# Two-layer graph attention block with residual add and layer normalisation

A Trainium2 kernel in raw Bass, and a series of changes to it. Each change is traced through the code, then its result is given.

Each engine runs its own instruction stream through `run_steps`: ten unrolled steps, a hardware loop of `BODY` = 16 steps per trip, and an unrolled tail. Step t works on several tiles at once, from the mask of tile t + 1 (lag −1) and the projection of tile t (lag 0) to the normalised output of tile t − 6. The tensor engine forms products and transposes in PSUM, the scalar engine does exponentials and copies, the vector engine does masks, maxima and statistics, GpSimd does the low parts and the attention scaling, and the sync engine loads and stores tile pairs. The SBUF buffers of per-tile data have two, four or eight slots indexed by the tile number. Counted semaphores, mostly one increment per tile, order every write before its readers and every slot's readers before its next write.

## The inputs

The reference program's inputs, by name, type and shape:

~~~text
x: float32 [64, 128, 256]
adj: int32 [64, 128, 128]
L0_gnn_W1: float32 [256, 512]
L0_gnn_att_src1: float32 [4, 128]
L0_gnn_att_dst1: float32 [4, 128]
L0_gnn_b1: float32 [512]
L0_gnn_W2: float32 [512, 256]
L0_gnn_att_src2: float32 [1, 256]
L0_gnn_att_dst2: float32 [1, 256]
L0_gnn_b2: float32 [256]
~~~

## The kernel

This version passes the check below.

~~~python
from contextlib import ExitStack
import concourse.bass as bass
from concourse import mybir
P = 128
ALU = mybir.AluOpType
ACT = mybir.ActivationFunctionType
AX = mybir.AxisListType
F32 = mybir.dt.float32
F32R = mybir.dt.float32r
BF16 = mybir.dt.bfloat16
I32 = mybir.dt.int32
NEG_SLOPE = 0.2
LN_EPS = 1e-5
MASKED = -(2.0 ** 100)
def gat_block_program(nc, x, xT, adj, W1, W1T, att1_cols, b1, W2, att2_b2, out):
    PAIRS, N, PAIR, D = x.shape
    B = PAIRS * PAIR
    F, H, _ = att1_cols.shape
    HF = H * F
    DO = W2.shape[1]
    assert N == P and F == P and D % P == 0 and DO == D
    KC = D // P
    HG = 2
    HH = H // HG
    GW = HH * F + 2 * HH
    NS = 2 * H
    SPLIT = 3
    Q = 32
    assert SPLIT * H <= Q
    W2C = DO + 2
    RING = 8
    BODY = 2 * RING
    EARLY = H - 1
    LAST = 6
    ctx = ExitStack()
    with ctx:
        def sb(name, shape, dt=F32):
            return ctx.enter_context(nc.sbuf_tensor(name, shape, dt))
        def psum(name, shape, dt=F32):
            return ctx.enter_context(nc.psum_tensor(name, shape, dt))
        def sem(name):
            return ctx.enter_context(nc.semaphore(name))
        w1 = sb("w1", [P, KC, HG, HH * F])
        w1_hi = sb("w1_hi", [P, KC, HG, GW], F32R)
        w1_lo = sb("w1_lo", [P, KC, HG, GW], F32R)
        w1T = sb("w1T", [P, H, KC, P])
        w2 = sb("w2", [P, H, W2C])
        w2_hi = sb("w2_hi", [P, H, W2C], F32R)
        w2_lo = sb("w2_lo", [P, H, W2C], F32R)
        bias1 = sb("bias1", [P, HG, HH * F])
        bias2 = sb("bias2", [P, W2C])
        att1 = sb("att1", [P, H, 2])
        b1_all = sb("b1_all", [P, HG, HH * F])
        att2_all = sb("att2_all", [P, 3, DO])
        prod2 = sb("prod2", [P, 2, H, DO])
        ones_r = sb("ones_r", [P, P], F32R)
        ones = sb("ones", [P, P])
        ident = sb("ident", [P, P])
        ident_bf = sb("ident_bf", [P, P], BF16)
        mask_ident = sb("mask_ident", [P, H, P], BF16)
        edge_limit = sb("edge_limit", [P, P])
        part_of = sb("part_of", [2 * Q, H])
        any_part = sb("any_part", [Q, 1])
        src_of = sb("src_of", [Q, H, P], BF16)
        minus_half = sb("minus_half", [P, 1])
        ln_eps = sb("ln_eps", [P, 1])
        zeros = sb("zeros", [P, NS])
        minus_one = sb("minus_one", [P, 1])
        x_sb = sb("x_sb", [P, RING, D])
        xT_sb = sb("xT_sb", [P, RING, KC, P])
        adj_sb = sb("adj_sb", [P, RING, P], I32)
        no_edge = sb("no_edge", [P, RING, P], BF16)
        xT_hi = sb("xT_hi", [P, 2, KC, P], F32R)
        xT_lo = sb("xT_lo", [P, 2, KC, P], F32R)
        xl = sb("xl", [P, 4, HG, GW])
        parts = sb("parts", [P, 2, P // Q, Q], BF16)
        rest = sb("rest", [P, 2, NS])
        src_rows = sb("src_rows", [Q, 2, P], BF16)
        pair_left = sb("pair_left", [2 * Q, 2, P], BF16)
        pair_right = sb("pair_right", [2 * Q, 2, H, P], BF16)
        pos1 = sb("pos1", [P, 2, H, P])
        neg_lrelu1 = sb("neg_lrelu1", [P, 2, H, P])
        negmax1 = sb("negmax1", [P, 2, H])
        prob1 = sb("prob1", [P, 2, H, P])
        den1 = sb("den1", [P, 2, H])
        rden1 = sb("rden1", [P, 2, H])
        attn1 = sb("attn1", [P, 2, H, P])
        attn1T = sb("attn1T", [P, 2, H, P])
        expu = sb("expu", [P, 2, H, P])
        hT = sb("hT", [P, 2, H, P])
        hT_hi = sb("hT_hi", [P, 2, H, P], F32R)
        hT_lo = sb("hT_lo", [P, 2, H, P], F32R)
        xl2 = sb("xl2", [P, 2, W2C])
        score2 = sb("score2", [P, 2, P])
        lrelu2 = sb("lrelu2", [P, 2, P])
        negmax2 = sb("negmax2", [P, 2])
        prob2 = sb("prob2", [P, 2, P])
        den2 = sb("den2", [P, 2])
        rden2 = sb("rden2", [P, 2])
        prob2T = sb("prob2T", [P, 2, P])
        resid = sb("resid", [P, 2, D])
        stats = sb("stats", [P, 2, 6])
        meanvar = sb("meanvar", [P, 2, 2])
        vareps = sb("vareps", [P, 2])
        rstd = sb("rstd", [P, 2])
        y_sb = sb("y_sb", [P, 4, D])
        ps_small = psum("ps_small", [P, 512])
        ps_xl = psum("ps_xl", [P, HG, 512])
        ps_z1 = psum("ps_z1", [P, H, P])
        ps_pT = psum("ps_pT", [P, H, P])
        ps_u = psum("ps_u", [P, H, P])
        ps_xl2 = psum("ps_xl2", [P, 512])
        ps_l2 = psum("ps_l2", [P, 512])
        ps_z2 = ps_small[:, 0:P]
        ps_rows = ps_small[:, 0:P].bitcast(BF16)[:, 0:P]
        ps_p2T = ps_l2[:, 0:P]
        ps_u2 = ps_l2[:, 0:DO]
        ps_w1_scores = ps_l2[:, 0:KC * NS].rearrange("p (c j n) -> p c j n", c=KC, j=HG)
        w1_in = sem("w1_in")
        w1T_in = sem("w1T_in")
        b1_in = sem("b1_in")
        w2_in = sem("w2_in")
        consts_ready = sem("consts_ready")
        mask_ident_ready = sem("mask_ident_ready")
        w1_hi_ready = sem("w1_hi_ready")
        w1_ready = sem("w1_ready")
        w1_scores_made = sem("w1_scores_made")
        w2_scores_ready = sem("w2_scores_ready")
        w2_hi_ready = sem("w2_hi_ready")
        w2_ready = sem("w2_ready")
        colsum_made = sem("colsum_made")
        bias2_ready = sem("bias2_ready")
        setup_step = sem("setup_step")
        x_in = [sem(f"x_in{k}") for k in range(RING // PAIR)]
        xT_in = [sem(f"xT_in{k}") for k in range(RING // PAIR)]
        adj_in = [sem(f"adj_in{k}") for k in range(RING // PAIR)]
        y_out = [sem(f"y_out{k}") for k in range(2)]
        xl_made = sem("xl_made")
        rows_made = sem("rows_made")
        z1_made = sem("z1_made")
        pT_made = sem("pT_made")
        u_made = sem("u_made")
        xl2_made = sem("xl2_made")
        z2_made = sem("z2_made")
        p2T_made = sem("p2T_made")
        u2_made = sem("u2_made")
        pos1_done = sem("pos1_done")
        prob1_done = sem("prob1_done")
        attn1T_done = sem("attn1T_done")
        rows_done = sem("rows_done")
        expu_done = sem("expu_done")
        h_hi_done = sem("h_hi_done")
        score2_done = sem("score2_done")
        prob2_done = sem("prob2_done")
        prob2T_done = sem("prob2T_done")
        mask_done = sem("mask_done")
        x_hi_done = sem("x_hi_done")
        scores_done = sem("scores_done")
        xl_done = sem("xl_done")
        src_pairs_done = sem("src_pairs_done")
        lrelu2_done = sem("lrelu2_done")
        max1_done = sem("max1_done")
        rden1_done = sem("rden1_done")
        hT_done = sem("hT_done")
        xl2_done = sem("xl2_done")
        max2_done = sem("max2_done")
        rden2_done = sem("rden2_done")
        resid_done = sem("resid_done")
        stats_done = sem("stats_done")
        meanvar_done = sem("meanvar_done")
        y_done = sem("y_done")
        rest_done = sem("rest_done")
        mid_done = sem("mid_done")
        parts_done = sem("parts_done")
        attn1_done = sem("attn1_done")
        x_lo_done = sem("x_lo_done")
        h_lo_done = sem("h_lo_done")
        vareps_done = sem("vareps_done")
        rstd_done = sem("rstd_done")
        STEPS = B + LAST
        LOOP0 = LAST + 4
        LOOPS = (B - 2 * PAIR - LOOP0) // BODY
        LOOP1 = LOOP0 + LOOPS * BODY
        def run_steps(eng, step):
            for t in range(LOOP0):
                step(0, t)
            with eng.Fori(0, LOOPS, 1) as i:
                for k in range(LOOP0, LOOP0 + BODY):
                    step(i, k)
            for t in range(LOOP1, STEPS):
                step(0, t)
        def live(t, lag):
            return not isinstance(t, int) or 0 <= t - lag < B
        def begun(t, lag):
            return not isinstance(t, int) or t >= lag
        block = ctx.enter_context(nc.Block())
        @block.sync
        def _(sp):
            def pair_of(ap, q):
                if isinstance(q, int):
                    return ap[q]
                return ap[bass.ds(q, 1)].rearrange("q n k d -> (q n) k d")
            def load_xT(q, k):
                slot = k % (RING // PAIR)
                if k * PAIR >= RING:
                    sp.wait_ge(x_lo_done, q * PAIR + PAIR - RING)
                sp.dma_start(xT_sb[:, slot * PAIR:slot * PAIR + PAIR].rearrange("p g c n -> p g (c n)"),
                             pair_of(xT, q)).then_inc(xT_in[slot], 16)
            def load_adj(q, k):
                slot = k % (RING // PAIR)
                if k * PAIR >= RING:
                    sp.wait_ge(mask_done, q * PAIR + PAIR - RING)
                sp.dma_start(adj_sb[:, slot * PAIR:slot * PAIR + PAIR, :], pair_of(adj, q)).then_inc(adj_in[slot], 16)
            def load_x(q, k):
                slot = k % (RING // PAIR)
                if k * PAIR >= RING:
                    sp.wait_ge(resid_done, q * PAIR + PAIR - RING)
                sp.dma_start(x_sb[:, slot * PAIR:slot * PAIR + PAIR, :], pair_of(x, q)).then_inc(x_in[slot], 16)
            def step(i, k):
                t = BODY * i + k
                q = BODY // PAIR * i
                if k % PAIR == 0 and live(t, -2 * PAIR):
                    load_xT(q + k // PAIR + 2, k // PAIR + 2)
                    load_adj(q + k // PAIR + 2, k // PAIR + 2)
                if k % PAIR == 0 and live(t, 0):
                    load_x(q + k // PAIR, k // PAIR)
                if (k - LAST) % PAIR == PAIR - 1 and live(t, LAST):
                    slot = (k - LAST) // PAIR % 2
                    sp.wait_ge(y_done, t - LAST + 1)
                    sp.dma_start(pair_of(out, q + (k - LAST) // PAIR),
                                 y_sb[:, slot * PAIR:slot * PAIR + PAIR, :]).then_inc(y_out[slot], 16)
            sp.dma_start(w1T[:].rearrange("p h c k -> p (h c k)"), W1T).then_inc(w1T_in, 16)
            load_xT(0, 0)
            load_adj(0, 0)
            sp.dma_start(w2[:, :, 0:DO], W2.rearrange("(h p) n -> p h n", p=P)).then_inc(w2_in, 16)
            load_xT(1, 1)
            load_adj(1, 1)
            run_steps(sp, step)
            for s in y_out:
                sp.wait_ge(s, 16 * (PAIRS // 2))
        @block.gpsimd
        def _(pool):
            nc.gpsimd.memset(ones[:], 1.0).then_inc(consts_ready, 1)
            nc.gpsimd.memset(edge_limit[:], 0.0).then_inc(consts_ready, 1)
            pool.wait_ge(consts_ready, 2)
            nc.gpsimd.affine_select(out=ident[:], in_=ones[:], compare_op=ALU.is_equal, fill=0.0, base=0,
                                    pattern=[[-1, P]], channel_multiplier=1).then_inc(consts_ready, 1)
            nc.gpsimd.affine_select(out=edge_limit[:], in_=edge_limit[:], compare_op=ALU.not_equal, fill=-3e38, base=0,
                                    pattern=[[-1, P]], channel_multiplier=1).then_inc(consts_ready, 1)
            nc.gpsimd.memset(minus_half[:], -0.5).then_inc(consts_ready, 1)
            nc.gpsimd.memset(minus_one[:], -1.0).then_inc(consts_ready, 1)
            nc.gpsimd.memset(ln_eps[:], LN_EPS).then_inc(consts_ready, 1)
            nc.gpsimd.memset(zeros[:], 0.0).then_inc(consts_ready, 1)
            nc.gpsimd.memset(parts[:], 0.0).then_inc(consts_ready, 1)
            pool.wait_ge(consts_ready, 9)
            pool.wait_ge(w1_hi_ready, 1)
            nc.gpsimd.tensor_tensor(w1_lo[:, KC - 1, HG - 1, 0:HH * F], w1[:, KC - 1, HG - 1],
                                    w1_hi[:, KC - 1, HG - 1, 0:HH * F].bitcast(F32), ALU.subtract).then_inc(w1_ready, 1)
            def split_x(i, k):
                t = BODY * i + k
                if begun(t, 2):
                    pool.wait_ge(xl_made, t - 1)
                pool.wait_ge(x_hi_done, t + 1)
                nc.gpsimd.tensor_tensor(xT_lo[:, k % 2], xT_sb[:, k % RING], xT_hi[:, k % 2].bitcast(F32),
                                        ALU.subtract).then_inc(x_lo_done, 1)
            def step(i, k):
                t = BODY * i + k
                if live(t, 0):
                    by_group = lambda ap: ap.rearrange("p (j s h) -> p j s h", j=HG, s=2)
                    b = k % 2
                    score = xl[:, k % 4, :, HH * F:GW].rearrange("p j (s h) -> p j s h", s=2)
                    hi, mid, lo = (parts[:, b, 0:2, p * H:(p + 1) * H].rearrange("p s (j h) -> p j s h", j=HG) for p in range(SPLIT))
                    no_shift, rst = by_group(zeros[:]), by_group(rest[:, b, :])
                    pool.wait_ge(scores_done, t + 1)
                    nc.gpsimd.tensor_tensor(rst, score, hi, ALU.subtract).then_inc(rest_done, 1)
                    pool.wait_ge(rest_done, t + 1)
                    nc.gpsimd.tensor_tensor(mid, rst, no_shift, ALU.add).then_inc(mid_done, 1)
                    pool.wait_ge(mid_done, t + 1)
                    nc.gpsimd.tensor_tensor(lo, rst, mid, ALU.subtract).then_inc(parts_done, 1)
                if live(t, 1):
                    b = (k - 1) % 2
                    pool.wait_ge(rden1_done, t)
                    if begun(t, 3):
                        pool.wait_ge(pT_made, t - 2)
                    nc.gpsimd.tensor_tensor(attn1[:, b], prob1[:, b],
                                            rden1[:, b, :].unsqueeze(2).broadcast_to([P, H, P]),
                                            ALU.mult).then_inc(attn1_done, 1)
                if live(t, -1):
                    split_x(i, k + 1)
                if t_is(t, 0):
                    pool.wait_ge(w2_hi_ready, 1)
                    layer2_low(slice(0, DO))
                    pool.wait_ge(w2_hi_ready, 2)
                    layer2_low(slice(DO, W2C))
                if live(t, 0):
                    deviation(i, k)
                    split_h(i, k)
                else:
                    split_h(i, k)
                    deviation(i, k)
            def deviation(i, k):
                t = BODY * i + k
                if live(t, 5):
                    b = (k - 5) % 2
                    pool.wait_ge(meanvar_done, t - 4)
                    nc.gpsimd.tensor_tensor(vareps[:, b:b + 1], meanvar[:, b, 1:2], ln_eps[:], ALU.add).then_inc(vareps_done, 1)
                    pool.wait_ge(vareps_done, t - 4)
                    if begun(t, 7):
                        pool.wait_ge(y_done, t - 6)
                    nc.gpsimd.tensor_tensor(rstd[:, b:b + 1], vareps[:, b:b + 1], minus_half[:],
                                            ALU.pow).then_inc(rstd_done, 1)
            def split_h(i, k):
                t = BODY * i + k
                if live(t, 2):
                    b = (k - 2) % 2
                    if begun(t, 4):
                        pool.wait_ge(xl2_made, t - 3)
                    pool.wait_ge(h_hi_done, t - 1)
                    nc.gpsimd.tensor_tensor(hT_lo[:, b], hT[:, b], hT_hi[:, b].bitcast(F32), ALU.subtract).then_inc(h_lo_done, 1)
            def layer2_low(columns):
                nc.gpsimd.tensor_tensor(w2_lo[:, :, columns], w2[:, :, columns], w2_hi[:, :, columns].bitcast(F32),
                                        ALU.subtract).then_inc(w2_ready, 1)
            split_x(0, 0)
            run_steps(pool, step)
        @block.scalar
        def _(act):
            act.dma_start(att1[:], att1_cols).then_inc(w1T_in, 16)
            act.dma_start(w1[:].rearrange("p c j n -> p c (j n)"), W1.rearrange("(c p) n -> p c n", p=P)).then_inc(w1_in, 16)
            act.dma_start(b1_all[:].rearrange("p j n -> p (j n)"), b1.partition_broadcast(P)).then_inc(b1_in, 16)
            act.dma_start(att2_all[:].rearrange("p v n -> p (v n)"),
                          att2_b2.partition_broadcast(P)).then_inc(w2_in, 16)
            act.wait_ge(consts_ready, 9)
            nc.scalar.mul(mask_ident[:], ident[:].unsqueeze(1).broadcast_to([P, H, P]), MASKED).then_inc(mask_ident_ready, 1)
            def step(i, k):
                t = BODY * i + k
                if live(t, 0):
                    b = k % 2
                    act.wait_ge(rows_made, t + 1)
                    if begun(t, 2):
                        act.wait_ge(z1_made, t - 1)
                        act.wait_ge(src_pairs_done, t - 1)
                    nc.scalar.copy(src_rows[:, b], ps_rows[0:Q]).then_inc(rows_done, 1)
                    nc.scalar.copy(pair_left[Q:2 * Q, b], ps_rows[Q:2 * Q]).then_inc(rows_done, 1)
                if live(t, 2):
                    b = (k - 2) % 2
                    act.wait_ge(u_made, t - 1)
                    if begun(t, 4):
                        act.wait_ge(hT_done, t - 3)
                    nc.scalar.activation(expu[:, b], ps_u[:, :, :], ACT.Exp, bias=minus_one[:, 0:1]).then_inc(expu_done, 1)
                if live(t, 4):
                    b = (k - 4) % 2
                    act.wait_ge(p2T_made, t - 3)
                    if begun(t, 6):
                        act.wait_ge(u2_made, t - 5)
                    nc.scalar.copy(prob2T[:, b], ps_p2T).then_inc(prob2T_done, 1)
                if live(t, 0):
                    b = k % 2
                    act.wait_ge(z1_made, t + 1)
                    if begun(t, 2):
                        act.wait_ge(max1_done, t - 1)
                    nc.scalar.activation(pos1[:, b], ps_z1[:, :, :], ACT.Relu, scale=1 / NEG_SLOPE - 1).then_inc(pos1_done, 1)
                if t_is(t, 0):
                    act.wait_ge(w2_scores_ready, 2 * H)
                    nc.scalar.copy(w2_hi[:, :, DO:W2C], w2[:, :, DO:W2C]).then_inc(w2_hi_ready, 1)
                if live(t, 2):
                    b = (k - 2) % 2
                    act.wait_ge(hT_done, t - 1)
                    if begun(t, 4):
                        act.wait_ge(xl2_made, t - 3)
                    nc.scalar.copy(hT_hi[:, b], hT[:, b]).then_inc(h_hi_done, 1)
                if live(t, 0):
                    pairs2_out(i, k)
                    attn1T_out(i, k)
                else:
                    attn1T_out(i, k)
                    pairs2_out(i, k)
                if live(t, 0):
                    b = k % 2
                    act.wait_ge(max1_done, t + 1)
                    if begun(t, 2):
                        act.wait_ge(attn1_done, t - 1)
                    for h in range(H // 2):
                        exp_head(b, h)
                if live(t, 3):
                    b = (k - 3) % 2
                    act.wait_ge(max2_done, t - 2)
                    if begun(t, 5):
                        act.wait_ge(p2T_made, t - 4)
                        act.wait_ge(rden2_done, t - 4)
                    nc.scalar.activation(prob2[:, b], lrelu2[:, b], ACT.Exp, bias=negmax2[:, b:b + 1],
                                         accum_out=den2[:, b:b + 1]).then_inc(prob2_done, 1)
                if live(t, 0):
                    for h in range(H // 2, H):
                        last = exp_head(k % 2, h)
                    last.then_inc(prob1_done, 1)
            def pairs2_out(i, k):
                t = BODY * i + k
                if live(t, 3):
                    b = (k - 3) % 2
                    act.wait_ge(z2_made, t - 2)
                    if begun(t, 5):
                        act.wait_ge(lrelu2_done, t - 4)
                    nc.scalar.activation(score2[:, b], ps_z2, ACT.Identity, bias=xl2[:, b, DO + 1:DO + 2]).then_inc(score2_done, 1)
            def attn1T_out(i, k):
                t = BODY * i + k
                if live(t, 1):
                    b = (k - 1) % 2
                    act.wait_ge(pT_made, t)
                    if begun(t, 3):
                        act.wait_ge(u_made, t - 2)
                    nc.scalar.copy(attn1T[:, b], ps_pT[:, :, :]).then_inc(attn1T_done, 1)
            def exp_head(b, h):
                return nc.scalar.activation(prob1[:, b, h], neg_lrelu1[:, b, h], ACT.Exp, scale=-1.0, bias=negmax1[:, b, h:h + 1],
                                            accum_out=den1[:, b, h:h + 1])
            act.wait_ge(w2_in, 16 * 2)
            nc.scalar.copy(w2_hi[:, :, 0:DO], w2[:, :, 0:DO]).then_inc(w2_hi_ready, 1)
            run_steps(act, step)
        @block.vector
        def _(dve):
            done = [0]
            def settle(last):
                done[0] += 1
                last.then_inc(setup_step, 1)
                dve.wait_ge(setup_step, done[0])
            def high_x(i, k):
                t = BODY * i + k
                dve.wait_ge(xT_in[k // PAIR % (RING // PAIR)], 16 * (BODY // RING * i + k // RING + 1))
                if begun(t, 2):
                    dve.wait_ge(xl_made, t - 1)
                nc.vector.tensor_copy(xT_hi[:, k % 2], xT_sb[:, k % RING]).then_inc(x_hi_done, 1)
            def layer2_scores(s):
                for h in range(H):
                    nc.vector.tensor_tensor_reduce(prod2[:, s, h], w2[:, h, 0:DO], att2_all[:, s], 1.0, 0.0, ALU.mult, ALU.add,
                                                   w2[:, h, DO + s:DO + s + 1]).then_inc(w2_scores_ready, 1)
            def layer2_bias():
                dve.wait_ge(colsum_made, 1)
                nc.vector.tensor_tensor(bias2[:, 0:DO], att2_all[:, 2], ps_xl2[:, 0:DO], ALU.subtract).then_inc(bias2_ready, 1)
                nc.vector.tensor_scalar(bias2[:, DO:W2C], ps_xl2[:, DO:W2C], -1.0, None, ALU.mult).then_inc(bias2_ready, 1)
                dve.wait_ge(bias2_ready, 2)
            def step(i, k):
                t = BODY * i + k
                if live(t, 0):
                    dve.wait_ge(xl_made, t + 1)
                    if begun(t, 4):
                        dve.wait_ge(u_made, t - 3)
                    if begun(t, 4):
                        dve.wait_ge(parts_done, t - 3)
                    if begun(t, 2):
                        dve.wait_ge(rows_made, t - 1)
                    score = ps_xl[:, :, HH * F:GW]
                    nc.vector.tensor_copy(parts[:, k % 2, 0:2, 0:H].rearrange("p s (j h) -> p j s h", j=HG),
                                          score.rearrange("p j (s h) -> p j s h", s=2))
                    nc.vector.tensor_copy(xl[:, k % 4, :, HH * F:GW], score).then_inc(scores_done, 1)
                    nc.vector.tensor_tensor(xl[:, k % 4, :, 0:HH * F], ps_xl[:, :, 0:HH * F], bias1[:], ALU.add).then_inc(xl_done, 1)
                if live(t, -1):
                    high_x(i, k + 1)
                if live(t, 6):
                    b, slot = (k - 6) % 2, (k - 6) % 4
                    dve.wait_ge(rstd_done, t - 5)
                    if begun(t, 10):
                        dve.wait_ge(y_out[slot // PAIR], 16 * (BODY // 4 * i + (k - 6) // 4))
                    nc.vector.tensor_scalar(y_sb[:, slot, :], resid[:, b, :], meanvar[:, b, 0:1], rstd[:, b:b + 1],
                                            ALU.subtract, ALU.mult).then_inc(y_done, 1)
                if live(t, -1):
                    make_mask(i, k + 1)
                if live(t, 1):
                    b = (k - 1) % 2
                    dve.wait_ge(prob1_done, t)
                    if begun(t, 3):
                        dve.wait_ge(attn1_done, t - 2)
                    nc.vector.reciprocal(rden1[:, b], den1[:, b]).then_inc(rden1_done, 1)
                if live(t, 0):
                    b = k % 2
                    dve.wait_ge(rows_done, 2 * t + 1)
                    if begun(t, 2):
                        dve.wait_ge(z1_made, t - 1)
                    nc.vector.tensor_tensor(pair_right[0:Q, b], src_rows[:, b].unsqueeze(1).broadcast_to([Q, H, P]), src_of[:],
                                            ALU.mult).then_inc(src_pairs_done, 1)
                if t_is(t, 0):
                    layer2_scores(1)
                if live(t, 5):
                    b = (k - 5) % 2
                    dve.wait_ge(resid_done, t - 4)
                    nc.vector.bn_stats(stats[:, b], resid[:, b]).then_inc(stats_done, 1)
                if t_is(t, 1):
                    layer2_bias()
                if live(t, 2):
                    b = (k - 2) % 2
                    dve.wait_ge(expu_done, t - 1)
                    if begun(t, 4):
                        dve.wait_ge(h_lo_done, t - 3)
                    nc.vector.scalar_tensor_tensor(hT[:, b], expu[:, b], 1.0, ps_u[:, :, :], ALU.min, ALU.max).then_inc(hT_done, 1)
                if live(t, 5):
                    dve.wait_ge(stats_done, t - 4)
                if live(t, 3):
                    b = (k - 3) % 2
                    dve.wait_ge(xl2_made, t - 2)
                    if begun(t, 5):
                        dve.wait_ge(u2_made, t - 4)
                    nc.vector.tensor_tensor(xl2[:, b], ps_xl2[:, 0:W2C], bias2[:], ALU.add).then_inc(xl2_done, 1)
                if live(t, 5):
                    b = (k - 5) % 2
                    nc.vector.bn_aggr(meanvar[:, b], stats[:, b]).then_inc(meanvar_done, 1)
                if live(t, 0):
                    dve.wait_ge(pos1_done, t + 1)
                    if begun(t, 2):
                        dve.wait_ge(prob1_done, t - 1)
                if live(t, 4):
                    b = (k - 4) % 2
                    dve.wait_ge(prob2_done, t - 3)
                    nc.vector.reciprocal(rden2[:, b:b + 1], den2[:, b:b + 1]).then_inc(rden2_done, 1)
                if live(t, 0):
                    b = k % 2
                    for h in range(H):
                        last = nc.vector.tensor_tensor_reduce(neg_lrelu1[:, b, h], ps_z1[:, h, :], pos1[:, b, h], -NEG_SLOPE, 3e38, ALU.add,
                                                              ALU.min, negmax1[:, b, h:h + 1])
                    last.then_inc(max1_done, 1)
                if live(t, 3):
                    b = (k - 3) % 2
                    dve.wait_ge(score2_done, t - 2)
                    if begun(t, 5):
                        dve.wait_ge(prob2_done, t - 4)
                    nc.vector.scalar_tensor_tensor(lrelu2[:, b], score2[:, b], NEG_SLOPE, score2[:, b], ALU.mult,
                                                   ALU.max).then_inc(lrelu2_done, 1)
                    dve.wait_ge(lrelu2_done, t - 2)
                    nc.vector.tensor_reduce(negmax2[:, b:b + 1], lrelu2[:, b], AX.X, ALU.max, negate=True).then_inc(max2_done, 1)
                if live(t, 4):
                    b = (k - 4) % 2
                    dve.wait_ge(x_in[(k - 4) // PAIR % (RING // PAIR)], 16 * (BODY // RING * i + (k - 4) // RING + 1))
                    dve.wait_ge(rden2_done, t - 3)
                    dve.wait_ge(u2_made, t - 3)
                    if begun(t, 6):
                        dve.wait_ge(y_done, t - 5)
                    nc.vector.scalar_tensor_tensor(resid[:, b], ps_u2, rden2[:, b:b + 1], x_sb[:, (k - 4) % RING],
                                                   ALU.mult, ALU.add).then_inc(resid_done, 1)
            def make_mask(i, k):
                t = BODY * i + k
                slot = k % RING
                dve.wait_ge(adj_in[slot // PAIR], 16 * (BODY // RING * i + k // RING + 1))
                if begun(t, RING):
                    dve.wait_ge(z2_made, t + 1 - RING)
                nc.vector.tensor_tensor(no_edge[:, slot], adj_sb[:, slot], edge_limit[:], ALU.is_le).then_inc(mask_done, 1)
            dve.wait_ge(consts_ready, 9)
            nc.vector.tensor_copy(ident_bf[:], ident[:])
            nc.vector.tensor_copy(ones_r[:], ones[:])
            for s in range(2):
                settle(nc.vector.tensor_reduce(part_of[s * Q:(s + 1) * Q], ident[s * Q:(s + 1) * Q, s * Q:s * Q + SPLIT * H]
                                               .rearrange("r (p h) -> r h p", h=H), AX.X, ALU.add))
            nc.vector.tensor_copy(src_of[:], part_of[0:Q].unsqueeze(2).broadcast_to([Q, H, P]))
            settle(nc.vector.tensor_reduce(any_part[:], part_of[0:Q], AX.X, ALU.add))
            for b in range(2):
                nc.vector.tensor_copy(pair_left[0:Q, b], any_part[:].broadcast_to([Q, P]))
                nc.vector.tensor_copy(pair_right[Q:2 * Q, b], part_of[Q:2 * Q].unsqueeze(2).broadcast_to([Q, H, P]))
            high_x(0, 0)
            dve.wait_ge(w1_in, 16)
            for c in reversed(range(KC)):
                nc.vector.tensor_copy(w1_hi[:, c, :, 0:HH * F], w1[:, c]).then_inc(w1_hi_ready, 1)
            def low_w1(c, groups):
                return nc.vector.tensor_tensor(w1_lo[:, c, groups, 0:HH * F], w1[:, c, groups],
                                               w1_hi[:, c, groups, 0:HH * F].bitcast(F32), ALU.subtract)
            dve.wait_ge(w1_hi_ready, KC)
            low_w1(KC - 1, slice(0, HG - 1))
            dve.wait_ge(w1_scores_made, 1)
            nc.vector.tensor_copy(w1_hi[:, :, :, HH * F:GW], ps_w1_scores).then_inc(w1_hi_ready, 1)
            for c in range(KC - 1):
                last = low_w1(c, slice(0, HG))
            last.then_inc(w1_ready, 1)
            dve.wait_ge(w1_hi_ready, KC + 1)
            nc.vector.tensor_tensor(w1_lo[:, :, :, HH * F:GW], ps_w1_scores, w1_hi[:, :, :, HH * F:GW].bitcast(F32),
                                    ALU.subtract).then_inc(w1_ready, 1)
            dve.wait_ge(b1_in, 16)
            settle(nc.vector.tensor_scalar(bias1[:], b1_all[:], 1.0, None, ALU.add))
            make_mask(0, 0)
            dve.wait_ge(w2_in, 16 * 2)
            layer2_scores(0)
            run_steps(dve, step)
        @block.tensor
        def _(pe):
            def step(i, k):
                t = BODY * i + k
                if live(t, 0):
                    pe.wait_ge(x_hi_done, t + 1)
                    if begun(t, 1):
                        pe.wait_ge(xl_done, t)
                    if t_is(t, 0):
                        pe.wait_ge(w1_hi_ready, KC + 1)
                    product1(xT_hi[:, k % 2], w1_hi, first=True)
                    pe.wait_ge(x_lo_done, t + 1)
                    product1(xT_lo[:, k % 2], w1_hi)
                    if t_is(t, 0):
                        pe.wait_ge(w1_ready, 3)
                    product1(xT_hi[:, k % 2], w1_lo, final=True).then_inc(xl_made, 1)
                if t_is(t, 1):
                    layer2_column_sums()
                if live(t, 2):
                    b = (k - 2) % 2
                    pe.wait_ge(attn1T_done, t - 1)
                    if begun(t, 3):
                        pe.wait_ge(hT_done, t - 2)
                    for h in range(H):
                        j, hh = h // HH, h % HH
                        last = nc.tensor.matmul(ps_u[:, h, :], xl[:, (k - 2) % 4, j, hh * F:(hh + 1) * F], attn1T[:, b, h],
                                                start=True, stop=True)
                    last.then_inc(u_made, 1)
                if t_is(t, 3):
                    pe.wait_ge(bias2_ready, 2)
                if live(t, 3):
                    pe.wait_ge(h_hi_done, t - 2)
                    if begun(t, 4):
                        pe.wait_ge(xl2_done, t - 3)
                    product2((k - 3) % 2, 0, EARLY)
                if live(t, 4):
                    b = (k - 4) % 2
                    pe.wait_ge(prob2_done, t - 3)
                    if begun(t, 5):
                        pe.wait_ge(resid_done, t - 4)
                    nc.tensor.transpose(ps_p2T, prob2[:, b], ident[:]).then_inc(p2T_made, 1)
                if live(t, 0):
                    pe.wait_ge(parts_done, t + 1)
                    if begun(t, 4):
                        pe.wait_ge(score2_done, t - 3)
                    nc.tensor.transpose(ps_rows, parts[:, k % 2].rearrange("p s c -> p (s c)"), ident_bf[:]).then_inc(rows_made, 1)
                if live(t, 3):
                    product2((k - 3) % 2, EARLY, 2 * H)
                    pe.wait_ge(h_lo_done, t - 2)
                    product2((k - 3) % 2, 2 * H, 3 * H).then_inc(xl2_made, 1)
                if live(t, 0):
                    b = k % 2
                    if t_is(t, 0):
                        pe.wait_ge(mask_ident_ready, 1)
                    pe.wait_ge(mask_done, t + 1)
                    pe.wait_ge(rows_done, 2 * t + 2)
                    pe.wait_ge(src_pairs_done, t + 1)
                    if begun(t, 1):
                        pe.wait_ge(max1_done, t)
                    z = ps_z1[:].rearrange("p h d -> p (h d)")
                    nc.tensor.matmul(z, no_edge[:, k % RING], mask_ident[:].rearrange("p h d -> p (h d)"), start=True, stop=False)
                    nc.tensor.matmul(z, pair_left[:, b], pair_right[:, b].rearrange("p h d -> p (h d)"), start=False,
                                     stop=True).then_inc(z1_made, 1)
                if live(t, 4):
                    b = (k - 4) % 2
                    pe.wait_ge(prob2T_done, t - 3)
                    nc.tensor.matmul(ps_u2, prob2T[:, b], xl2[:, b, 0:DO], start=True, stop=True).then_inc(u2_made, 1)
                if live(t, 1):
                    b = (k - 1) % 2
                    pe.wait_ge(attn1_done, t)
                    if begun(t, 2):
                        pe.wait_ge(attn1T_done, t - 1)
                    for h in range(H):
                        last = nc.tensor.transpose(ps_pT[:, h, :], attn1[:, b, h], ident[:])
                    last.then_inc(pT_made, 1)
                if live(t, 3):
                    b = (k - 3) % 2
                    pe.wait_ge(xl2_done, t - 2)
                    if begun(t, 3) and live(t, 0):
                        pe.wait_ge(rows_done, 2 * t + 2)
                    if begun(t, 4):
                        pe.wait_ge(score2_done, t - 3)
                    nc.tensor.matmul(ps_z2, no_edge[:, (k - 3) % RING], mask_ident[:, 0, :], start=True, stop=False)
                    nc.tensor.matmul(ps_z2, xl2[:, b, DO:DO + 1].broadcast_to([P, P]), ident[:],
                                     start=False, stop=True).then_inc(z2_made, 1)
            def product1(x_part, w_part, first=False, final=False):
                for j in range(HG):
                    for c in range(KC):
                        last = nc.tensor.matmul(ps_xl[:, j, 0:GW], x_part[:, c, :], w_part[:, c, j, :],
                                                start=(first and c == 0), stop=(final and c == KC - 1))
                return last
            def product2(b, begin, end):
                for m in range(begin, end):
                    h_part = hT_hi if m < 2 * H else hT_lo
                    w_part = w2_lo if H <= m < 2 * H else w2_hi
                    last = nc.tensor.matmul(ps_xl2[:, 0:W2C], h_part[:, b, m % H], w_part[:, m % H, :], start=(m == 0),
                                            stop=(m == 3 * H - 1))
                return last
            def layer2_column_sums():
                pe.wait_ge(w2_ready, 2)
                for h in range(H):
                    nc.tensor.matmul(ps_xl2[:, 0:W2C], ones_r[:], w2_hi[:, h, :], start=(h == 0), stop=False)
                    last = nc.tensor.matmul(ps_xl2[:, 0:W2C], ones_r[:], w2_lo[:, h, :], start=False, stop=(h == H - 1))
                last.then_inc(colsum_made, 1)
            pe.wait_ge(consts_ready, 9)
            pe.wait_ge(w1T_in, 16 * 2)
            by_head = ps_w1_scores.rearrange("p c j (s h) -> p c j h s", s=2)
            for c in range(KC):
                for h in range(H):
                    last = nc.tensor.matmul(by_head[:, c, h // HH, h % HH, :], w1T[:, h, c, :], att1[:, h, :], start=True, stop=True)
            last.then_inc(w1_scores_made, 1)
            run_steps(pe, step)
def t_is(t, number):
    return isinstance(t, int) and t == number
def kernel(**inputs):
    import numpy as _np
    import concourse.bacc as _bacc
    from concourse import mybir as _mybir
    from concourse.bass_utils import run_bass_kernel_spmd as _run
    nc = _bacc.Bacc("TRN2", target_bir_lowering=False, num_devices=1)
    x, adj = _np.asarray(inputs['x']), _np.asarray(inputs['adj'])
    B, N, D = x.shape
    laid = {
        'x': x.reshape(B // 2, 2, N, D).transpose(0, 2, 1, 3),
        'xT': x.reshape(B // 2, 2, N, D // P, P).transpose(0, 4, 1, 3, 2).reshape(B // 2, P, 2, -1),
        'adj': adj.reshape(B // 2, 2, N, N).transpose(0, 2, 1, 3),
    }
    W1, W2, H = inputs['L0_gnn_W1'], inputs['L0_gnn_W2'], inputs['L0_gnn_att_src1'].shape[0]
    columns = lambda names: _np.stack([_np.asarray(inputs[n]) for n in names], axis=-1)
    laid['W1'] = W1
    laid['W1T'] = W1.reshape(D, H, P).transpose(2, 1, 0).reshape(P, -1)
    laid['att1'] = columns(['L0_gnn_att_src1', 'L0_gnn_att_dst1']).transpose(1, 0, 2)
    laid['b1'] = inputs['L0_gnn_b1']
    laid['W2'] = W2
    laid['att2_b2'] = _np.concatenate([_np.asarray(inputs[n]).reshape(-1) for n in
                                       ('L0_gnn_att_src2', 'L0_gnn_att_dst2', 'L0_gnn_b2')])
    arrays, args = {}, []
    for name, a in laid.items():
        a = _np.ascontiguousarray(a)
        arrays[f"in_{name}_dram"] = a
        args.append(nc.dram_tensor(f"in_{name}_dram", a.shape, _mybir.dt.from_np(a.dtype), kind="ExternalInput").ap())
    args.append(nc.dram_tensor("out_0_dram", (B // 2, N, 2, D), _mybir.dt.float32, kind="ExternalOutput").ap())
    gat_block_program(nc, *args)
    r = _run(nc, [arrays], core_ids=[0])
    return r.results[0]["out_0_dram"].transpose(0, 2, 1, 3).reshape(B, N, D)
~~~

## The check

Each version is built for the chip and then run in the instruction-level simulator with its race detector on. The run must end, and the outputs must be finite and agree with the reference within bounds. A version can fail by a data race (a PSUM bank conflict among them), a semaphore race, a deadlock, NaN or inf, wrong values, a read of memory that it has not written, or a refusal by the build. The simulator fills memory that was never written with NaN and refuses most reads of bytes that still belong to an earlier tile.

## Change 1, to the kernel above

~~~diff
--- before.py
+++ after.py
@@ -484,6 +484,8 @@
                     nc.vector.bn_stats(stats[:, b], resid[:, b]).then_inc(stats_done, 1)
                 if t_is(t, 1):
                     layer2_bias()
+                if live(t, -1):
+                    make_mask(i, k + 1)
                 if live(t, 2):
                     b = (k - 2) % 2
                     dve.wait_ge(expu_done, t - 1)
~~~

The vector engine calls `make_mask(i, k + 1)` a second time in every step up to B − 2, after `layer2_bias()`, while the earlier call stays in place. Two things are to be checked: whether the value of `mask_done` that `load_adj` waits for implies that every read of the `adj_sb` slot has finished, and whether the second write of each `no_edge` slot is ordered before the tensor engine's matmuls that read it.

Setup raises `mask_done` to 1 for tile 0; each later tile n now raises it to 2n and then to 2n + 1. `load_adj(4, 4)` refills slots 0 and 1 and waits for 4·2 + 2 − 8 = 2, the count after tile 1's first call. Its second call has still to read slot 1 of `adj_sb`, so the count no longer implies finished reads.

For tile t the tensor engine also waits for `src_pairs_done` at t + 1, raised in step t by an instruction queued behind both mask writes of step t − 1. Its matmuls are covered; the two writes of step 0 are not ordered against each other. In step 0 both write slot 1 of `no_edge`, and the only waits between them are `dve.wait_ge(rows_done, 2 * t + 1)` and the second call's own wait on `adj_in`, which the first call had already passed. The wait on `rows_done` leads back through `rows_made` and `parts_done` to `scores_done`, raised before the first mask write.

This needs no load beyond that of pair 0, whereas pair 4's load must first pass `x_lo_done` at 2 and then land. Two writes of equal bytes would not harm a chip; the early load would.

Verdict: it fails with a data race.

Result: the version failed with a data race.

~~~text
RaceCondition: Single-core race (core 0)
WRITE(no_edge) without proper synchronization with prior op WRITE(no_edge) which is DVE instruction #32, but this WRITE is only synchronized with DVE instructions through #29.
Prior Instruction I-2203 : DVE TensorTensor wait:S[adj_in0]>=16 out=[dt.bfloat16@no_edge_set+128:[[1024, 128], [1, 128]]] in=[dt.int32@adj_sb_set+128:[[1024, 128], [1, 128]], dt.float32@edge_limit_set:[[128, 128], [1, 128]]] op=AluOpType.is_le  update:S[mask_done]++1
Current Instruction I-2211 : DVE TensorTensor wait:S[adj_in0]>=16 out=[dt.bfloat16@no_edge_set+128:[[1024, 128], [1, 128]]] in=[dt.int32@adj_sb_set+128:[[1024, 128], [1, 128]], dt.float32@edge_limit_set:[[128, 128], [1, 128]]] op=AluOpType.is_le  update:S[mask_done]++1
~~~

## Change 2, to the kernel above

~~~diff
--- before.py
+++ after.py
@@ -461,8 +461,6 @@
                         dve.wait_ge(y_out[slot // PAIR], 16 * (BODY // 4 * i + (k - 6) // 4))
                     nc.vector.tensor_scalar(y_sb[:, slot, :], resid[:, b, :], meanvar[:, b, 0:1], rstd[:, b:b + 1],
                                             ALU.subtract, ALU.mult).then_inc(y_done, 1)
-                if live(t, -1):
-                    make_mask(i, k + 1)
                 if live(t, 1):
                     b = (k - 1) % 2
                     dve.wait_ge(prob1_done, t)
@@ -484,6 +482,8 @@
                     nc.vector.bn_stats(stats[:, b], resid[:, b]).then_inc(stats_done, 1)
                 if t_is(t, 1):
                     layer2_bias()
+                if live(t, -1):
+                    make_mask(i, k + 1)
                 if live(t, 2):
                     b = (k - 2) % 2
                     dve.wait_ge(expu_done, t - 1)
@@ -515,6 +515,11 @@
                         last = nc.vector.tensor_tensor_reduce(neg_lrelu1[:, b, h], ps_z1[:, h, :], pos1[:, b, h], -NEG_SLOPE, 3e38, ALU.add,
                                                               ALU.min, negmax1[:, b, h:h + 1])
                     last.then_inc(max1_done, 1)
+                if t_is(t, B + 1):
+                    b = (k - 2) % 2
+                    dve.wait_ge(xl2_made, t - 3)
+                    dve.wait_ge(h_hi_done, t - 1)
+                    nc.vector.tensor_tensor(hT_lo[:, b], hT[:, b], hT_hi[:, b].bitcast(F32), ALU.subtract).then_inc(h_lo_done, 1)
                 if live(t, 3):
                     b = (k - 3) % 2
                     dve.wait_ge(score2_done, t - 2)
~~~

The vector engine's `make_mask` call moves to after `layer2_bias()`, and at step `B + 1` the vector engine also computes `hT_lo`, with `split_h` left as it was. Two things are to be checked: whether `mask_done` from the later place still reaches its waiters without a circular wait, and whether all writes of the last tile's `hT_lo` are ordered against each other and against `product2`.

In step t the moved call makes the mask of tile t + 1, which the tensor engine needs first for `ps_z1` in step t + 1. The waits now ahead of it include `rows_done` at 2t + 1, whose transpose precedes the `ps_z1` matmuls of step t, and, in step 1, `colsum_made`, whose matmuls precede the `ps_z1` matmuls of step 1. The wait on `bias2_ready` is for the vector engine's own two instructions just before it, and those on `prob1_done`, `attn1_done`, `z1_made` and `resid_done` are for tiles before t. `load_adj` for pair q waits for 2q − 6, masks seven or more tiles older than that pair. No wait leads back to the moved mask, so no circle forms.

`split_h` still runs at step B + 1, for tile B − 1, and writes `hT_lo[:, b]` with b = (k − 2) % 2. The new vector instruction writes the same slot. GpSimd and the vector engine both wait for `xl2_made` at B − 2 and `h_hi_done` at B; neither waits for the other, so the two writes are unordered.

The total of `h_lo_done` becomes B + 1, while `product2` of tile B − 1 waits for B, so it can also read beside the second write. That read belongs to step B + 2, behind one of the two increments; the clash of the writes needs no such read.

Verdict: it fails with a data race.

Result: the version failed with a data race.

~~~text
RaceCondition: Single-core race (core 0)
WRITE(hT_lo) without proper synchronization with prior op WRITE(hT_lo) which is DVE instruction #1552, but this WRITE is only synchronized with DVE instructions through #1548.
Prior Instruction I-3863 : DVE TensorTensor wait:S[h_hi_done]>=64 out=[dt.float32r@hT_lo_set+512:[[1024, 128], [1, 512]]] in=[dt.float32@hT_set+512:[[1024, 128], [1, 512]], dt.float32@hT_hi_set+512:[[1024, 128], [1, 512]]] op=AluOpType.subtract  update:S[h_lo_done]++1
Current Instruction I-1038 :  PL TensorTensor wait:S[h_hi_done]>=64 out=[dt.float32r@hT_lo_set+512:[[1024, 128], [1, 512]]] in=[dt.float32@hT_set+512:[[1024, 128], [1, 512]], dt.float32@hT_hi_set+512:[[1024, 128], [1, 512]]] op=AluOpType.subtract  update:S[h_lo_done]++1
~~~

## Change 3, to the kernel above

~~~diff
--- before.py
+++ after.py
@@ -311,7 +311,7 @@
                                             ALU.pow).then_inc(rstd_done, 1)
             def split_h(i, k):
                 t = BODY * i + k
-                if live(t, 2):
+                if live(t, 2) and not t_is(t, B + 1):
                     b = (k - 2) % 2
                     if begun(t, 4):
                         pool.wait_ge(xl2_made, t - 3)
@@ -515,6 +515,11 @@
                         last = nc.vector.tensor_tensor_reduce(neg_lrelu1[:, b, h], ps_z1[:, h, :], pos1[:, b, h], -NEG_SLOPE, 3e38, ALU.add,
                                                               ALU.min, negmax1[:, b, h:h + 1])
                     last.then_inc(max1_done, 1)
+                if t_is(t, B + 1):
+                    b = (k - 2) % 2
+                    dve.wait_ge(xl2_made, t - 3)
+                    dve.wait_ge(h_hi_done, t - 1)
+                    nc.vector.tensor_tensor(hT_lo[:, b], hT[:, b], hT_hi[:, b].bitcast(F32), ALU.subtract).then_inc(h_lo_done, 1)
                 if live(t, 3):
                     b = (k - 3) % 2
                     dve.wait_ge(score2_done, t - 2)
~~~

At step `B + 1` the `hT_lo` subtraction for the last tile runs on the vector engine instead of in the GpSimd engine's `split_h`. Two things are to be checked: whether the vector engine's increment of `h_lo_done` can come only after all of the GpSimd engine's increments, and whether the waits on `xl2_made` and `h_hi_done` cover the `hT_lo` slot's last readers and the `hT_hi` write.

`split_h` now runs at steps 2 to B, so GpSimd raises `h_lo_done` B − 1 times. In step B + 1 the vector engine passes `dve.wait_ge(xl2_made, t - 2)`, a count of B − 1, before it reaches the new block. The tensor engine raises that count with the product of tile B − 2, issued behind `pe.wait_ge(h_lo_done, t - 2)` at B − 1. All of GpSimd's increments are therefore in, and the vector engine's is number B, the count that `product2` of tile B − 1 awaits.

Slot (B − 1) % 2 of `hT_lo` last held tile B − 3. The wait for `xl2_made` at B − 2 means that the product reading it has finished, and that product itself had waited for GpSimd's write. `h_hi_done` at B follows the scalar engine's copy into `hT_hi`, which waits for `hT_done` at B, so both inputs are written.

The vector engine raises that `hT_done` earlier in the same step. The scalar engine's waits ahead of the copy need nothing that the vector engine issues after the new block, so no circle forms.

Verdict: it passes the check.

Result: the version passed the check.
